# A change to a kernel

A Trainium2 kernel in raw Bass. Each change is traced through the code before it is run; then its result is given, and at the end why.

## The inputs

From the reference program:

~~~python
kernel_name = 'mk_decoder_postln_d2_seqx_r4_977c6f'
~~~

The reference program's inputs, by name, type and shape:

~~~text
x: float32 [8, 256, 512]
ctx_1024: float32 [8, 256, 256]
fside_BxSx2_0: float32 [8, 256, 2]
mask_BxS2_bf1: bool [8, 256]
L0_attn_Wq: float32 [512, 2048]
L0_attn_Wk: float32 [512, 512]
L0_attn_Wv: float32 [512, 512]
L0_attn_Wo: float32 [2048, 512]
L0_xattn_Wq: float32 [512, 2048]
L0_xattn_Wk: float32 [256, 1024]
L0_xattn_Wv: float32 [256, 1024]
L0_xattn_Wo: float32 [2048, 512]
L0_ffn_gate_w: float32 [8, 512]
L0_ffn_W: float32 [512, 512]
L0_ffn_atoms: float32 [64, 4096]
L0_ffn_expert_atom_weights: float32 [8, 64]
L0_ffn_importance: float32 [8, 4096]
L0_ffn_mask_idx: int32 [4096]
L1_attn_Wq: float32 [512, 512]
L1_attn_Wk: float32 [512, 128]
L1_attn_Wv: float32 [512, 128]
L1_attn_Wo: float32 [512, 512]
L1_xattn_Wq: float32 [512, 512]
L1_xattn_Wkv: float32 [256, 1024]
L1_xattn_Wout: float32 [512, 512]
L1_xattn_bout: float32 [512]
L1_ffn_SU_ug: float32 [512]
L1_ffn_SU_dp: float32 [2048]
L1_ffn_Wscale_ug: float32 [4096]
L1_ffn_Wscale_dp: float32 [512]
L1_ffn_W_up: float32 [2048, 512]
L1_ffn_W_gate: float32 [2048, 512]
L1_ffn_W_down: float32 [512, 2048]
~~~

## The kernel

This version passes the check below. Parts that the changes do not touch are left out, as marked.

~~~python
import numpy as np
import concourse.bass as bass
from concourse import mybir
# ... lines 4 to 9 stand in the diff
AX = mybir.AxisListType
P = 128
BATCH, SEQ, DIM = 8, 256, 512
TILES = SEQ // P
NTILE = BATCH * TILES
DC = DIM // P
# ... lines 16 to 21 stand in the diff
C_ID, C_OWN, C_BAND, C_CAUSAL, C_HAD, C_NHAD, C_COS, C_SIN, C_FREQ, C_RANK, C_BEFORE, C_SPARE, C_OWN_T, C_SLOT = (
    0, 128, 256, 512, 768, 896, 1024, 1056, 1088, 1096, 1112, 1240, 1241, 1369)
C_COLS = C_SLOT + 2 * NTILE + EXPERTS
def constants():
# ... lines 26 to 39 left out
    half = 8
# ... lines 41 to 54 left out
class Chip:
    def __init__(self, nc, ctx):
        sb = lambda name, shape, dt=FP32: ctx.enter_context(nc.sbuf_tensor(name, shape, dt))
        self.nc = nc
        self.x = sb("x_all", [P, NTILE + TILES, DIM])
# ... lines 60 to 70 stand in the diff
    def __init__(self, buf, size):
        self.buf, self.size, self.at = buf, size, 0
    def __call__(self, *shape):
        n = int(np.prod(shape))
        flat = self.buf[:, self.at:self.at + n]
        self.at += n
        assert self.at <= self.size, self.at
        names = "abcd"[:len(shape)]
        if len(shape) == 1:
            return flat
        return flat.rearrange(f"p ({' '.join(names)}) -> p {' '.join(names)}",
                              **{n_: s for n_, s in zip(names, shape)})
def clear_semaphores(nc, semaphores):
    with nc.Block() as block:
        @block.sync
        def _(sp):
            for sem in semaphores:
                sp.sem_clear(sem)
def ln_vector(dve, chip, out_banks, batch, s, it):
    for t in range(TILES):
        last = dve.tensor_tensor(chip.res[:, t, :], out_banks[t][:, :],
                                 chip.x[:, bass.ds(batch * TILES + t, 1), :], ALU.add)
    last.then_inc(s["out_read"], 1)
# ... lines 94 to 100 left out
    for _ in range(3):
# ... lines 102 to 107 left out
def ln_rows(dve, chip, batch, s):
    for t in range(TILES):
        dve.bn_stats(chip.stat[:, t, 0:6], chip.res[:, t, :])
# ... lines 111 to 115 left out
    for t in range(TILES):
        last = dve.tensor_scalar(chip.x[:, bass.ds(batch * TILES + t, 1), :], chip.res[:, t, :],
                                 chip.stat[:, t, 6:7], chip.rstd[:, t:t + 1], ALU.subtract, ALU.mult)
    last.then_inc(s["x_ready"], 1)
# ... lines 120 to 143 stand in the diff
    KVW = groups * HD
    PAIRS = H // 2
    NK, NV = groups // 2, TILES * KVW // 512
    NJ = NK + NV + PAIRS + 2 + (2 if cross else 0)
    assert NJ % 2 == 0
# ... lines 149 to 163 stand in the diff
        ctx_sb, ctxT = carve(TILES, CTX_DIM), carve(CC, SEQ)
        mask8 = carve(BATCH * SEQ // 4).bitcast(mybir.dt.uint8)
        bias, maskcol8 = carve(SEQ), carve(BATCH * TILES // 4).bitcast(mybir.dt.uint8)
        maskcol = carve(BATCH * TILES)
        mc = carve(TILES)
    kv_src = ctxT if cross else chip.xT
    KEYS = [(0, 2), (0, 2)] if cross else [(0, 1), (0, 2)]
    COL = [0, 256]
    proj = chip.bank[0:2]
    score = chip.bank[2:4]
    trans = chip.bank[4]
    obank = chip.bank[5]
    out = chip.bank[6:8]
    with c:
# ... lines 178 to 185 stand in the diff
            if cross:
                sp.dma_start(ctx_sb, ctx_dram[0, :, :].rearrange("(t p) d -> p t d", p=P)).then_inc(s["ctx_loaded"], 16)
                sp.dma_start(mask8, mask_dram.rearrange("b s -> (b s)").partition_broadcast(P)).then_inc(s["mask_loaded"], 16)
                with nc.allow_non_contiguous_dma(reason="2048 mask bytes onto the partitions"):
# ... lines 190 to 201 stand in the diff
                for j in range(2):
                    for i in range(4):
                        cc, t = 2 * j + i // 2, i % 2
                        last = pe.transpose(proj[j][:, 128 * i:128 * i + 128],
                                            chip.xs[:, t, cc * P:(cc + 1) * P], chip.ident)
# ... lines 207 to 217 stand in the diff
                    pe.wait_ge(s["ctx_loaded"], it * 16 + 16)
                    for cc in range(CC):
# ... lines 220 to 222 left out
                        last.then_inc(s["proj_ready"], 1)
                    pe.drain().then_inc(s["ctx_used"], 1)
                pe.wait_ge(w.wk_loaded, 16)
                for n in range(NK):
                    b = bank()
                    if n == 0:
                        pe.wait_ge(s["proj_copied"], it * NJ + j + 1)
                    for i in range(2):
                        g = 2 * n + i
                        for cc in range(KC):
                            last = pe.matmul(b[:, i * SEQ:(i + 1) * SEQ], wk[:, cc, g * HD:(g + 1) * HD],
                                             kv_src[:, cc, :], start=(cc == 0), stop=(cc == KC - 1))
                    last.then_inc(s["proj_ready"], 1)
                pe.wait_ge(w.wv_loaded, 16)
                for n in range(NV):
                    b = bank()
                    t, col = n % TILES, n // TILES * 512
                    for cc in range(KC):
                        last = pe.matmul(b[:, :], kv_src[:, cc, t * P:(t + 1) * P], wv[:, cc, col:col + 512],
# ... lines 242 to 255 stand in the diff
                    if h >= 2:
                        pe.wait_ge(s["masked"], it * H + h - 1)
                    g = h * groups // H
# ... lines 259 to 263 left out
                def turn(h):
                    pe.wait_ge(s["probs_ready"], it * H + h + 1)
                    if h >= 1:
                        pe.wait_ge(s["probsT_copied"], it * H + h)
# ... lines 268 to 272 left out
                def values(h):
                    pe.wait_ge(s["probsT_copied"], it * H + h + 1)
                    if h >= 1:
                        pe.wait_ge(s["heads_copied"], it * H + h)
                    g = h * groups // H
                    for k in range(TILES):
                        q0 = 0 if cross else k * P
                        last = pe.matmul(obank[:, (h % 2) * SEQ + q0:(h % 2 + 1) * SEQ], v[:, k, g * HD:(g + 1) * HD],
                                         probsT[:, h % 2, k * SEQ + q0:(k + 1) * SEQ],
                                         start=(k == 0), stop=(k == TILES - 1), skip_group_check=True)
                    last.then_inc(s["heads_ready"], 1)
                def output(h0, h1):
                    if h0 == 0:
                        pe.wait_ge(w.wo_loaded, 16)
                    pe.wait_ge(s["heads_copied"], it * H + h1)
# ... lines 288 to 291 left out
                    if h1 == H:
                        last.then_inc(s["out_ready"], 1)
                for step in range(H + 5):
# ... lines 295 to 298 left out
                    if step == H:
                        pe.wait_ge(s["xs_ready"], it + 2)
                        pe.wait_ge(s["proj_copied"], it * NJ + NJ)
# ... lines 302 to 304 left out
                    if 4 <= step < H + 4:
                        turn(step - 4)
                    if step >= 5:
                        values(step - 5)
                    if step == H + 1:
# ... lines 310 to 323 stand in the diff
                    nonlocal j
                    act.wait_ge(s["proj_ready"], it * NJ + j + 3)
                    copy(dst, proj[j % 2][:, 0:cols]).then_inc(s["proj_copied"], 1)
                    j += 1
                if cross:
                    for cc in range(CC):
                        evacuate(ctxT[:, cc, :], SEQ)
                for n in range(NK):
                    evacuate(kT[:, 2 * n:2 * n + 2, :].rearrange("p g q -> p (g q)"))
                for n in range(NV):
                    t, col = n % TILES, n // TILES * 512
                    if cross:
                        if n == 0:
                            act.wait_ge(s["bias_ready"], it + 1)
                        act.wait_ge(s["proj_ready"], it * NJ + j + 3)
                        act.activation(v[:, t, col:col + 512], proj[j % 2][:, :], ACT.Copy, scale=mc[:, t:t + 1])\
                           .then_inc(s["proj_copied"], 1)
# ... lines 341 to 343 left out
                for step in range(H + 5):
                    if step < H and step % 2 == 0:
                        evacuate(qT[:, step // 2 % 2, :])
                    if 1 <= step <= H:
                        h = step - 1
                        act.wait_ge(s["masked"], it * H + h + 1)
# ... lines 350 to 353 left out
                        last.then_inc(s["exp_ready"], 1)
                    if step == H // 2:
# ... lines 356 to 368 stand in the diff
                dve.drain()
            with dve.Fori(0, BATCH) as it:
                if cross:
# ... lines 372 to 374 left out
                    dve.tensor_scalar(bias, bias, 1.0, -LOW, ALU.subtract, ALU.mult).then_inc(s["bias_ready"], 1)
                    dve.drain()
                for step in range(H + 4):
                    if step >= 4:
                        h = step - 4
                        dve.wait_ge(s["probsT_ready"], it * H + h + 1)
                        if cross:
                            dve.tensor_copy(probsT[:, h % 2, :], trans[:, :]).then_inc(s["probsT_copied"], 1)
                        else:
                            dve.tensor_copy(probsT[:, h % 2, 0:SEQ], trans[:, 0:SEQ])
                            dve.tensor_copy(probsT[:, h % 2, SEQ + P:], trans[:, SEQ + P:])\
                               .then_inc(s["probsT_copied"], 1)
                    if step < H:
                        h = step
                        dve.wait_ge(s["scores_ready"], it * H + h + 1)
# ... lines 390 to 403 left out
                    if 1 <= step <= H:
                        h = step - 1
                        dve.wait_ge(s["exp_ready"], it * H + h + 1)
                        dve.reciprocal(inv[:, h % SLOTS, :], den[:, h % SLOTS, :])
                        dve.drain()
                        for t, (k0, nk) in enumerate(KEYS):
# ... lines 410 to 425 stand in the diff
        self.products = nc.dram_tensor("expert_products", (SLOTS_OF_TOKENS * P, DIM), FP32).ap()
# ... lines 427 to 446 stand in the diff
                .then_inc(self.set_added, 16)
            pool.wait_ge(self.set_added, 16 * (i + 1))
def start(nc, chip, x_dram, const_dram, t, atoms_dram, mix_dram, importance_dram, index_dram, load_weights):
    c = ExitStack()
    big = c.enter_context(nc.sbuf_tensor("expert_big", [P, 12288], FP32))
    carve = Carve(c.enter_context(nc.sbuf_tensor("expert_work", [P, 4096], FP32)), 4096)
    zero = t.zero[:, :]
    atoms = big[0:ATOMS, 0:NSPARSE]
    importance = big[0:EXPERTS, 4096:4096 + NSPARSE]
    same = big[:, 8192:8192 + SETS * P].rearrange("p (i s) -> p i s", i=SETS)
# ... lines 457 to 461 left out
    before = carve(SETS)
# ... lines 463 to 466 left out
    with c:
        s = {n: c.enter_context(nc.semaphore(f"{n}_e")) for n in (
# ... lines 469 to 471 left out
        c.callback(clear_semaphores, nc, list(s.values()))
        block = c.enter_context(nc.Block())
        @block.sync
        def _(sp):
            sp.dma_start(index, index_dram.rearrange("(p i) -> p i", i=SETS)).then_inc(s["index_loaded"], 16)
            sp.dma_start(mix, mix_dram).then_inc(s["mix_loaded"], 16)
            sp.dma_start(chip.const[:, :], const_dram).then_inc(s["const_loaded"], 16)
            sp.dma_start(importance, importance_dram).then_inc(s["importance_loaded"], 16)
            sp.dma_start(atoms, atoms_dram).then_inc(s["atoms_loaded"], 16)
            sp.dma_start(chip.x[:, 0:NTILE, :], x_dram.rearrange("b (t p) d -> p (b t) d", p=P)).then_inc(s["x_loaded"], 16)
            load_weights(sp)
            sp.wait_ge(s["zeros_ready"], 1)
            t.clear(sp)
            sp.wait_ge(s["x_loaded"], 16)
# ... lines 486 to 517 left out
        def _(act):
            act.wait_ge(s["mix_max"], 1)
            act.activation(mix, mix, ACT.Exp, bias=mstat[:, 1:2], accum_out=mstat[:, 2:3]).then_inc(s["mix_exp"], 1)
            act.wait_ge(s["imp_ready"], 1)
            act.activation(flat(gate), chip.bank[1][:, 0:SETS * EXPERTS], ACT.Exp, scale=-1.0)\
               .then_inc(s["imp_exp"], 1)
# ... lines 524 to 576 left out
def experts(nc, chip, t, gate_dram, w_dram):
    DVE_TILES = 8
    UNROLL = 4
    c = ExitStack()
    chip.sequence_buffers(c, "m")
    weights = c.enter_context(nc.sbuf_tensor("weights_m", [P, 26624], FP32))
    WT = weights[:, 0:DC * DIM].rearrange("p (c r) -> p c r", c=DC)
    at = DC * DIM
# ... lines 585 to 588 left out
    carve = Carve(c.enter_context(nc.sbuf_tensor("work_m", [P, 11264], FP32)), 11264)
    xT, xs = [chip.xT, carve(DC, SEQ)], [chip.xs, carve(TILES, DIM)]
    stats = carve(NTILE, 8)
    rstd, newton, variance = (carve(NTILE) for _ in range(3))
    shared = carve(2 * UNROLL * DIM)
# ... lines 594 to 600 left out
    logit, low, key, one, two, sent, place, count = (carve(NTILE, EXPERTS) for _ in range(8))
    before = carve(NTILE + 1, EXPERTS)
# ... lines 603 to 609 left out
    slot_expert_int = carve(SLOTS_OF_TOKENS).bitcast(INT32)
    tick, ticks = carve(1), carve(2 * TILES)
    rank = chip.const[:, C_RANK:C_RANK + EXPERTS].unsqueeze(1).to_broadcast([P, NTILE, EXPERTS])
# ... lines 613 to 615 left out
    wide = lambda a: a.unsqueeze(2).to_broadcast([P, NTILE, EXPERTS])
    by_tile = lambda cols: cols.rearrange("p (t e) -> p t e", t=NTILE)
    ranks, counts = (by_tile(chip.bank[1][:, i * NTILE * EXPERTS:(i + 1) * NTILE * EXPERTS]) for i in range(2))
    with c:
# ... lines 620 to 630 stand in the diff
        def _(sp):
            sp.dma_start(gate_rows, gate_dram).then_inc(s["gate_loaded"], 16)
            sp.dma_start(w_rows, w_dram.rearrange("(c p) n -> p c n", p=P)).then_inc(s["w_loaded"], 16)
            for cc in range(DC):
                if cc >= 2:
                    sp.wait_ge(s["chunk_used"], cc - 1)
# ... lines 637 to 643 stand in the diff
            with sp.Fori(1, SLOTS_OF_TOKENS // UNROLL) as it:
                for k in range(UNROLL):
                    sp.wait_ge(s["slot_turned"], it * UNROLL + k + 1 - UNROLL)
                    sp.dma_start(slot_rows[:, k, :], t.rows[bass.ds(it * (UNROLL * P) + k * P, P), :]).then_inc(slot_loaded[k], 16)
            sp.wait_ge(s["x_ready"], 2)
        @block.tensor
        def _(pe):
            def transpose_pair(pair):
                for u in range(2):
                    pe.wait_ge(s["xs_ready"], 2 * pair + u + 1)
# ... lines 654 to 686 left out
            pe.matmul(counts, chip.const[:, C_HAD:C_HAD + 1].to_broadcast([P, P]), sent, start=True, stop=True)\
              .then_inc(s["ranks_ready"], 1)
            with pe.Fori(0, BATCH // 2) as it:
                transpose_pair(it + BATCH // 2)
                for u in range(2):
                    pe.wait_ge(s["xT_copied"], 4 * it + 2 * BATCH + 2 * u + 2)
                    for tile in range(TILES):
                        pe.wait_ge(s["dense_copied"], 4 * it + 2 * u + tile + 1)
# ... lines 695 to 728 left out
        def _(act):
            copy = lambda dst, src: act.activation(dst, src, ACT.Copy)
# ... lines 731 to 784 left out
        def _(dve):
# ... lines 786 to 849 left out
            dve.tensor_copy(dest_int, dest).then_inc(s["dest_ready"], 1)
# ... lines 851 to 866 left out
            with dve.Fori(0, BATCH) as it:
                dve.wait_ge(s["dense_copied"], it * TILES + TILES + 2)
                dve.memset(tick, 0.0)
                rows = total[:, bass.ds(it * TILES, TILES), :]
# ... lines 871 to 876 left out
            with dve.Fori(1, SLOTS_OF_TOKENS // UNROLL) as it:
                for k in range(UNROLL):
                    dve.wait_ge(s["slot_done"], it * UNROLL + k + 1)
                    dve.wait_ge(stored[k], 16 * it)
                    dve.tensor_copy(product[:, k, :], out[k % 2][:, :]).then_inc(s["product_copied"], 1)
            with dve.Fori(0, BATCH // 2) as it:
                for u in range(2):
                    n = 2 * it + u
                    dve.wait_ge(back[u], 64 * it + 64)
                    dve.memset(tick, 0.0)
                    rows = [total[:, bass.ds(n * TILES + tile, 1), :] for tile in range(TILES)]
# ... lines 888 to 902 left out
            for tile in range(DVE_TILES):
                last = dve.tensor_scalar(chip.x[:, tile, :], total[:, tile, :],
                                         stats[:, tile, 6:7], rstd[:, tile:tile + 1], ALU.subtract, ALU.mult)
            last.then_inc(s["x_ready"], 1)
        @block.gpsimd
        def _(pool):
            for cc in range(DC):
                pool.wait_ge(chunk_loaded[cc % 2], 16 * (cc // 2 + 1))
                pool.tensor_copy(M[:, cc, :, 0:DIM // 2], stage[:, cc % 2, :].rearrange("p (r e) -> p e r", e=EXPERTS)[:, :, 0:DIM // 2])\
                    .then_inc(s["chunk_used2"], 1)
            pool.wait_ge(s["dest_ready"], 1)
            place_of = lambda tile, i: bass.IndirectOffsetOnAxis(ap=dest_int[:, i, tile:tile + 1].bitcast(mybir.dt.uint32), axis=0)
# ... lines 915 to 921 stand in the diff
                    pool.dma_start(t.products[bass.ds(it * (UNROLL * P) + k * P, P), :], product[:, k, :]).then_inc(stored[k], 16)
            for k in range(UNROLL):
                pool.wait_ge(stored[k], 16 * (SLOTS_OF_TOKENS // UNROLL))
            for n in range(BATCH):
                if n >= 2:
                    pool.wait_ge(returned, n - 1)
                for tile in range(TILES):
# ... lines 929 to 935 stand in the diff
        assert len(first) % 2 == 0 and len(each) % 2 == 0
        self.first, self.each = first, each
        self.name = {n: j for j, (n, _) in enumerate(each)}
        self.name_first = {n: j for j, (n, _) in enumerate(first)}
    def count(self, uses, engine):
        return sum(e == engine for _, e in uses)
    def place(self, name, batch):
        if batch is None:
# ... lines 944 to 962 left out
def rotary_tables(nc, chip, keep, fside_dram):
    NT = NTILE + TILES
    chip.rot_sin, chip.rot_cos = (keep.enter_context(nc.sbuf_tensor(n, [P, NT, HW], FP32)) for n in ("rot_sin", "rot_cos"))
    with ExitStack() as c:
        sb = lambda name, shape: c.enter_context(nc.sbuf_tensor(name, shape, FP32))
        pos = sb("pos", [P, NT, 2])
        ang, turns, red = sb("ang", [P, NT, 8]), sb("turns", [P, NT, 8]), sb("red", [P, NT, 8])
        loaded, reduced, taken = (c.enter_context(nc.semaphore(n)) for n in ("pos_loaded", "ang_reduced", "sin_taken"))
        block = c.enter_context(nc.Block())
# ... lines 972 to 976 left out
        def _(sp):
            sp.wait_ge(reduced, 1)
            with nc.allow_non_contiguous_dma(reason="two positions a token"):
                sp.dma_start(pos[:, 0:NTILE, :], fside_dram.rearrange("b (t p) a -> p (b t) a", p=P)).then_inc(loaded, 16)
        @block.scalar
        def _(act):
            for i, table in enumerate((chip.rot_sin, chip.rot_cos)):
                act.wait_ge(reduced, i + 2)
                odd = table[:, :, :].rearrange("p n (f two) -> p n f two", two=2)[:, :, :, 1]
                act.activation(odd, red[:, :, :], ACT.Sin).then_inc(taken, 1)
# ... lines 987 to 1015 left out
def attention_narrow(nc, chip, wq_dram, wk_dram, wv_dram, wo_dram, ctx_dram=None, bias_dram=None,
                     fside_dram=None):
    cross = ctx_dram is not None
    tag = "y" if cross else "c"
    KC = CC if cross else DC
    KVH = NH if cross else 8
    KW = KVH * HW
# ... lines 1023 to 1029 left out
    sb = lambda name, shape, dt=FP32: c.enter_context(nc.sbuf_tensor(f"{name}_{tag}", shape, dt))
    wq, wo = sb("wq", [P, DC, DIM]), sb("wo", [P, DC, DIM])
    wk, wv = sb("wk", [P, KC, KW]), sb("wv", [P, KC, KW])
# ... lines 1033 to 1045 left out
        ctx_sb, ctxT = sb("ctx", [P, TILES, CTX_DIM]), sb("ctxT", [P, CC, SEQ])
# ... lines 1047 to 1068 left out
    with c:
# ... lines 1070 to 1074 left out
        block = c.enter_context(nc.Block())
# ... lines 1076 to 1078 left out
        def _(sp):
            sp.dma_start(wk[:, :, :], wk_dram.rearrange("(c p) n -> p c n", p=P)).then_inc(s["wk_loaded"], 16)
            sp.dma_start(wq[:, :, :], wq_dram.rearrange("(c p) n -> p c n", p=P)).then_inc(s["wq_loaded"], 16)
            sp.dma_start(wv[:, :, :], wv_dram.rearrange("(c p) n -> p c n", p=P)).then_inc(s["wv_loaded"], 16)
            if cross:
                sp.dma_start(ctx_sb[:, :, :], ctx_dram[0, :, :].rearrange("(t p) d -> p t d", p=P))\
                  .then_inc(s["ctx_loaded"], 16)
            sp.dma_start(wo[:, :, :], wo_dram.rearrange("(c p) n -> p c n", p=P)).then_inc(s["wo_loaded"], 16)
            if cross:
                sp.dma_start(bout[:, :], bias_dram.partition_broadcast(P)).then_inc(s["bias_loaded"], 16)
                with sp.Fori(1, BATCH) as it:
                    sp.wait_ge(s["ctx_used"], it)
                    sp.dma_start(ctx_sb[:, :, :], ctx_dram[bass.ds(it, 1), :, :].rearrange("b (t p) d -> p (b t) d", p=P))\
                      .then_inc(s["ctx_loaded"], 16)
                sp.wait_ge(s["ctx_used"], BATCH)
                sp.dma_start(ctx_sb[:, :, :], ctx_dram[0, :, :].rearrange("(t p) d -> p t d", p=P))\
                  .then_inc(s["ctx_loaded"], 16)
            sp.wait_ge(s["x_ready"], BATCH)
# ... lines 1097 to 1106 left out
        def _(pe):
# ... lines 1108 to 1115 left out
            def prepare(name, batch, par):
# ... lines 1117 to 1133 left out
                elif name[0] in "qkv" and name[1] != "T":
# ... lines 1135 to 1143 left out
                    w, src, chunks = {"q": (wq, chip.xT, DC), "k": (wk, kv_src, KC), "v": (wv, kv_src, KC)}[name[0]]
                    width = DIM if name[0] == "q" else KW
# ... lines 1146 to 1192 left out
            def values(h, batch, par):
                pe.wait_ge(s["exp_ready"], batch * NH + h + 1)
                if h % 8 == 0 and h >= 16:
                    pe.wait_ge(s["heads_copied"], batch * 4 + h // 8 - 1)
                r = VW * (h % 4)
                b = hbank[h // 8 % 2]
                col = h // 4 % 2 * SEQ
                kh = h if cross else h // 4
                for k in range(TILES):
                    q0 = 0 if cross else k * P
                    last = pe.matmul(b[r:r + VW, col + q0:col + SEQ], v[:, par, k, kh, :],
                                     probsT[:, h % PTS, k * SEQ + q0:(k + 1) * SEQ],
                                     start=(k == 0), stop=(k == TILES - 1), skip_group_check=True)
                last.then_inc(s["values_ready"], 1)
                if h % 8 == 7:
                    pe.drain().then_inc(s["heads_ready"], 1)
# ... lines 1209 to 1266 left out
        def _(act):
            copy = lambda dst, src: act.activation(dst, src, ACT.Copy)
# ... lines 1269 to 1325 left out
        def _(dve):
# ... lines 1327 to 1330 left out
            def rotate(name, batch, par):
# ... lines 1332 to 1336 left out
                width = heads_ * HW
# ... lines 1338 to 1356 left out
                if q:
                    d = parts[:, t, :, :].rearrange("p h (r l w) -> p l h r w", r=2, l=2)
                    hi, lo = [d[:, 0]], [d[:, 1]]
                elif cross:
                    d = parts[:, t, :, :].rearrange("p h (l r w) -> p l h r w", r=2, l=2)
                    hi, lo = [d[:, 0]], [d[:, 1]]
                else:
                    d = flat_parts[:, 0:KVH * P].rearrange("p (h c l r w) -> p l c h r w", c=2, r=2, l=2, w=HW)
                    hi, lo = [d[:, 0, 0], d[:, 0, 1]], [d[:, 1, 0], d[:, 1, 1]]
# ... lines 1366 to 1401 left out
            def negate():
                dve.drain()
                hi, lo = neg_hl[:, :, :, 0, :], neg_hl[:, :, :, 1, :]
# ... lines 1405 to 1470 left out
INTER = 2048
MC = INTER // P
BLOCK = 2
# ... lines 1474 to 1477 left out
def hadamard_inputs(nc, chip, y_hi, y_lo, down, sign_up_dram, down_dram, scale_down_dram):
    with ExitStack() as c:
        sb = lambda name, shape: c.enter_context(nc.sbuf_tensor(name, shape, FP32))
        rows = sb("down_rows", [P, DC, INTER])
        sign, scale = sb("sign_up", [P, DC]), sb("scale_down", [P, DC])
        half, folded = sb("half_turned", [P, DC, SEQ]), sb("folded", [P, DC, SEQ])
        chip.sequence_buffers(c, "h")
        xs, xT = chip.xs, chip.xT
# ... lines 1486 to 1491 left out
        block = c.enter_context(nc.Block())
        @block.sync
        def _(sp):
            with nc.allow_non_contiguous_dma(reason="512 signs and scales onto the partitions"):
                sp.dma_start(sign[:, :], sign_up_dram.rearrange("(c p) -> p c", p=P)).then_inc(s["small_loaded"], 16)
                sp.dma_start(scale[:, :], scale_down_dram.rearrange("(c p) -> p c", p=P)).then_inc(s["small_loaded"], 16)
            for o in range(DC):
                sp.dma_start(rows[:, o, :], down_dram[o * P:(o + 1) * P, :]).then_inc(rows_loaded[o], 16)
        @block.tensor
        def _(pe):
            for b in range(BATCH + 1):
                chunks = (2 * b, 2 * b + 1) if b < BATCH else ()
# ... lines 1504 to 1535 left out
        def _(act):
            copy = lambda dst, src, **k: act.activation(dst, src, ACT.Copy, **k)
# ... lines 1538 to 1565 left out
        def _(dve):
# ... lines 1567 to 1572 left out
            def butterfly(dst, src, first, w):
                lo, hi = src[:, first:first + w], src[:, first + w:first + 2 * w]
# ... lines 1575 to 1607 left out
def hadamard_ffn(nc, chip, sign_up_dram, sign_down_dram, scale_up_dram, scale_down_dram,
                 up_dram, gate_dram, down_dram):
    with ExitStack() as c:
        sb = lambda name, shape, dt=FP32: c.enter_context(nc.sbuf_tensor(name, shape, dt))
# ... lines 1612 to 1614 left out
        rows = sb("ug_rows", [P, BLOCK, 2, DIM])
# ... lines 1616 to 1626 left out
        block = c.enter_context(nc.Block())
# ... lines 1628 to 1630 left out
        def _(sp):
# ... lines 1632 to 1635 left out
            def load(blk):
                for kind, w in enumerate((gate_dram, up_dram)):
                    src = w[bass.ds(blk * (BLOCK * P), BLOCK * P), :].rearrange("(c p) n -> p c n", p=P)
                    sp.dma_start(rows[:, :, kind, :], src).then_inc(s["rows_loaded"], 16)
# ... lines 1640 to 1724 left out
        def _(dve):
# ... lines 1726 to 1741 left out
            def pair_of_blocks(i, upper):
                for par in range(2):
# ... lines 1744 to 1759 left out
                    for g in range(NGROUP):
                        split_weights(blk + 1, 1 - par, g)
                        for m in range(BLOCK):
# ... lines 1763 to 1768 left out
                            dve.tensor_tensor(h_lo[:, g % 2, m, :], h[:, :], h_hi[:, g % 2, m, :].bitcast(FP32),
                                              ALU.subtract).then_inc(s["h_lo_ready"], 1)
# ... lines 1771 to 1777 left out
def last_norm(nc, chip, out_dram):
    NT = 4
    with ExitStack() as c:
        sb = lambda name, shape: c.enter_context(nc.sbuf_tensor(name, shape, FP32))
        stat, agg = sb("last_stat", [P, NTILE, 6]), sb("last_agg", [P, NTILE, 2])
        var, rstd, newton = sb("last_var", [P, NTILE]), sb("last_rstd", [P, NTILE]), sb("last_newton", [P, NTILE])
        done, stored = c.enter_context(nc.semaphore("rows_done")), c.enter_context(nc.semaphore("rows_stored"))
        block = c.enter_context(nc.Block())
        @block.sync
        def _(sp):
            out = out_dram.rearrange("b (t p) d -> p (b t) d", p=P)
            for i in range(NTILE // NT):
                sp.wait_ge(done, i + 1)
                sp.dma_start(out[:, i * NT:(i + 1) * NT, :], chip.x[:, i * NT:(i + 1) * NT, :]).then_inc(stored, 16)
            sp.wait_ge(stored, 16 * (NTILE // NT))
        @block.vector
        def _(dve):
            for i in range(NTILE // NT):
                r = slice(i * NT, (i + 1) * NT)
                for t in range(i * NT, (i + 1) * NT):
                    dve.bn_stats(stat[:, t, :], chip.x[:, t, :])
                dve.drain()
                for t in range(i * NT, (i + 1) * NT):
                    dve.bn_aggr(agg[:, t, :], stat[:, t, :])
                dve.drain()
                rsqrt(dve, rstd[:, r], agg[:, r, 1], var[:, r], newton[:, r])
                for t in range(i * NT, (i + 1) * NT):
                    last = dve.tensor_scalar(chip.x[:, t, :], chip.x[:, t, :], agg[:, t, 0:1], rstd[:, t:t + 1],
                                             ALU.subtract, ALU.mult)
                last.then_inc(done, 1)
def decoder(nc, x, ctx_1024, fside, mask, const, a0_wq, a0_wk, a0_wv, a0_wo, x0_wq, x0_wk, x0_wv, x0_wo,
            gate_w, ffn_w, atoms, mix, importance, mask_idx, a1_wq, a1_wk, a1_wv, a1_wo,
            x1_wq, x1_wkv, x1_wout, x1_bout, su_ug, su_dp, ws_ug, ws_dp, w_up, w_gate, w_down, out):
# ... lines 1811 to 1825 stand in the diff
        hadamard_ffn(nc, chip, su_ug, su_dp, ws_ug, ws_dp, w_up, w_gate, w_down)
        last_norm(nc, chip, out)
_INS = ['x', 'ctx_1024', 'fside_BxSx2_0', 'mask_BxS2_bf1', 'const', 'L0_attn_Wq', 'L0_attn_Wk', 'L0_attn_Wv', 'L0_attn_Wo',
# ... lines 1829 to 1845 left out
~~~

## The check

Each version is built for the chip and then run in the instruction-level simulator with its race detector on. The run must end, and the outputs must be finite and agree with the reference within bounds. A version can fail by a data race, a semaphore race, a deadlock, NaN or inf, wrong values, a read of memory that it has not written, or a refusal by the build. The simulator fills memory that was never written with NaN and refuses most reads of bytes that still belong to an earlier tile.

## Change 1, to the kernel above

~~~diff
--- before.py
+++ after.py
@@ -4,6 +4,7 @@
 from contextlib import ExitStack
 FP32 = mybir.dt.float32
 INT32 = mybir.dt.int32
+FP32R = mybir.dt.float32r
 BF16 = mybir.dt.bfloat16
 ALU = mybir.AluOpType
 ACT = mybir.ActivationFunctionType
@@ -16,6 +17,7 @@
 CTX_DIM = 256
 CC = CTX_DIM // P
 EXPERTS, ATOMS, NSPARSE = 8, 64, 4096
+SETS = NSPARSE // P
 LOW = -1e30
 FLOOR = -3e38
 EPS = 1e-5
@@ -60,11 +62,18 @@
         self.const = sb("const", [P, C_COLS])
         self.ident = self.const[:, C_ID:C_ID + P]
         self.bank = [ctx.enter_context(nc.psum_tensor(f"bank{i}", [P, 512], FP32)) for i in range(8)]
-    def sequence_buffers(self, ctx, tag):
+        ring = lambda name, n: [ctx.enter_context(nc.semaphore(f"{name}{i}")) for i in range(n)]
+        self.lo_stored, self.lo_there = ring("lo_stored", 2), ring("lo_there", 2)
+        self.products_stored, self.products_back = ring("products_stored", 4), ring("products_back", 2)
+        self.set_added, self.rows_sent = (ctx.enter_context(nc.semaphore(n)) for n in ("set_added", "rows_sent"))
+    def sequence_buffers(self, ctx, tag, shared=None):
         sb = lambda name, shape: ctx.enter_context(self.nc.sbuf_tensor(f"{name}_{tag}", shape, FP32))
         self.xs = sb("x_static", [P, TILES, DIM])
-        self.xT = sb("xT", [P, DC, SEQ])
-        self.res = sb("residual", [P, TILES, DIM])
+        if shared is None:
+            self.xT = sb("xT", [P, DC, SEQ])
+            self.res = sb("residual", [P, TILES, DIM])
+        else:
+            self.res = shared[:, 0:TILES * DIM // SEQ, :].rearrange("p a b -> p (a b)").rearrange("p (t d) -> p t d", t=TILES)
         self.stat = sb("ln_stats", [P, TILES, 8])
         self.var, self.rstd, self.newton = (sb(n, [P, TILES]) for n in ("ln_var", "ln_rstd", "ln_newton"))
 class Carve:
@@ -120,24 +129,27 @@
 QCHUNKS = 4
 class WideWeights:
     def __init__(self, nc, ctx, tag, groups, kv_chunks):
-        sb = lambda name, chunks, width: ctx.enter_context(nc.sbuf_tensor(f"{name}_{tag}", [P, chunks, width], FP32))
+        sb = lambda name, chunks, width, dt=FP32: ctx.enter_context(nc.sbuf_tensor(f"{name}_{tag}", [P, chunks, width], dt))
         self.wk, self.wv = sb("wk", kv_chunks, groups * P), sb("wv", kv_chunks, groups * P)
-        self.wq, self.wo = sb("wq", DC, 16 * P), sb("wo", 16, DIM)
-        sem = lambda name: ctx.enter_context(nc.semaphore(f"{name}_loaded_{tag}"))
-        self.wk_loaded, self.wv_loaded, self.wo_loaded = sem("wk"), sem("wv"), sem("wo")
-        self.wq_loaded = [sem(f"wq{i}") for i in range(QCHUNKS)]
-    def load(self, sp, wq_dram, wk_dram, wv_dram, wo_dram):
+        self.wq_hi, self.wo = sb("wq_hi", DC, 16 * P, FP32R), sb("wo", 16, DIM)
+        self.wq_whole = self.wo[:, :, :].rearrange("p a b -> p (a b)").rearrange("p (c n) -> p c n", c=DC)
+        sem = lambda name: ctx.enter_context(nc.semaphore(f"{name}_{tag}"))
+        self.wk_loaded, self.wv_loaded, self.wo_loaded = sem("wk_loaded"), sem("wv_loaded"), sem("wo_loaded")
+        self.wq_loaded = [sem(f"wq{i}_loaded") for i in range(QCHUNKS)]
+        self.wq_rounded = sem("wq_rounded")
+    def columns(self, i):
+        n = 16 * P // QCHUNKS
+        return slice(i * n, (i + 1) * n)
+    def load(self, sp, wq_dram, wk_dram, wv_dram):
         rows = lambda a: a.rearrange("(c p) n -> p c n", p=P)
         sp.dma_start(self.wk[:, :, :], rows(wk_dram)).then_inc(self.wk_loaded, 16)
         sp.dma_start(self.wv[:, :, :], rows(wv_dram)).then_inc(self.wv_loaded, 16)
-        n = 16 * P // QCHUNKS
         for i in range(QCHUNKS):
-            sp.dma_start(self.wq[:, :, i * n:(i + 1) * n], rows(wq_dram)[:, :, i * n:(i + 1) * n])\
+            sp.dma_start(self.wq_whole[:, :, self.columns(i)], rows(wq_dram)[:, :, self.columns(i)])\
               .then_inc(self.wq_loaded[i], 16)
-        sp.dma_start(self.wo[:, :, :], rows(wo_dram)).then_inc(self.wo_loaded, 16)
     def semaphores(self):
-        return [self.wk_loaded, self.wv_loaded, self.wo_loaded] + self.wq_loaded
-def attention_wide(nc, chip, w, groups, scale, load=None, ctx_dram=None, mask_dram=None, pool_work=None):
+        return [self.wk_loaded, self.wv_loaded, self.wo_loaded, self.wq_rounded] + self.wq_loaded
+def attention_wide(nc, chip, w, groups, scale, wo_dram, load=None, ctx_dram=None, mask_dram=None, table=None):
     H, HD = 16, 128
     cross = ctx_dram is not None
     KC = CC if cross else DC
@@ -149,15 +161,20 @@
     SLOTS = 5
     tag = "x" if cross else "s"
     c = ExitStack()
-    chip.sequence_buffers(c, tag)
-    wk, wv, wq, wo = w.wk, w.wv, w.wq, w.wo
-    carve = Carve(c.enter_context(nc.sbuf_tensor(f"work_{tag}", [P, 14848], FP32)), 14848)
+    x_parts = [c.enter_context(nc.sbuf_tensor(f"xT_{n}_{tag}", [P, DC, SEQ], FP32R)) for n in ("hi", "lo")]
+    x_hi, x_lo = x_parts
+    wq_lo = [c.enter_context(nc.sbuf_tensor(f"wq_lo{i}_{tag}", [P, DC, 2 * HD], FP32R)) for i in range(2)]
+    wq_lo_dram = nc.dram_tensor(f"wq_lo_{tag}", (H // 2, P, DC, 2 * HD), FP32R).ap()
+    wk, wv, wo = w.wk, w.wv, w.wo
+    WORK = 14848 if cross else 10880
+    carve = Carve(c.enter_context(nc.sbuf_tensor(f"work_{tag}", [P, WORK], FP32)), WORK)
     qT = carve(2, 512)
     kT = carve(groups, SEQ)
     v = carve(TILES, KVW)
     probs = carve(SLOTS, 2 * SEQ)
     probsT = carve(2, 2 * SEQ)
     oT = carve(H, SEQ)
+    chip.sequence_buffers(c, tag, oT if cross else None)
     mx, neg, den, inv = carve(SLOTS, 2), carve(SLOTS, 2), carve(SLOTS, 2), carve(SLOTS, 2)
     tick = carve(1)
     if cross:
@@ -178,8 +195,13 @@
         s = {n: c.enter_context(nc.semaphore(f"{n}_{tag}")) for n in (
             "xs_ready", "proj_ready", "proj_copied",
             "scores_ready", "masked", "exp_ready", "probs_ready", "probsT_ready",
-            "probsT_copied", "heads_ready", "heads_copied", "out_ready", "x_ready", "out_read", "ctx_loaded", "ctx_used", "mask_loaded", "bias_ready")}
-        c.callback(clear_semaphores, nc, list(s.values()) + w.semaphores())
+            "probsT_copied", "heads_ready", "heads_copied", "out_ready", "x_ready", "out_read", "ctx_loaded", "ctx_used", "mask_loaded", "bias_ready",
+            "x_lo_ready")}
+        lo_made = [c.enter_context(nc.semaphore(f"lo_made{i}_{tag}")) for i in range(2)]
+        lo_stored, lo_there = chip.lo_stored, chip.lo_there
+        c.callback(clear_semaphores, nc, list(s.values()) + lo_made + lo_stored + lo_there + w.semaphores())
+        def queries_done(it, pair):
+            return it * NJ + (NJ - 2 - PAIRS) + pair + 3
         block = c.enter_context(nc.Block())
         @block.sync
         def _(sp):
@@ -190,12 +212,46 @@
                     sp.dma_start(maskcol8, mask_dram.rearrange("b (t p) -> p (b t)", p=P)).then_inc(s["mask_loaded"], 16)
             if load:
                 w.load(sp, *load)
+            for slot in range(2):
+                sp.wait_ge(lo_made[slot], PAIRS // 2)
+            sp.dma_start(wo[:, :, :], wo_dram.rearrange("(c p) n -> p c n", p=P)).then_inc(w.wo_loaded, 16)
+            if table:
+                table.clear_rows(sp)
             if cross:
                 with sp.Fori(1, BATCH) as it:
                     sp.wait_ge(s["ctx_used"], it)
                     sp.dma_start(ctx_sb, ctx_dram[bass.ds(it, 1), :, :].rearrange("b (t p) d -> p (b t) d", p=P))\
                       .then_inc(s["ctx_loaded"], 16)
             sp.wait_ge(s["x_ready"], BATCH)
+        @block.gpsimd
+        def _(pool):
+            for pair in range(PAIRS):
+                cols, slot = slice(2 * pair * HD, 2 * (pair + 1) * HD), pair % 2
+                whole, hi = w.wq_whole[:, :, cols], w.wq_hi[:, :, cols]
+                if pair % (PAIRS // QCHUNKS) == 0:
+                    pool.wait_ge(w.wq_loaded[pair * QCHUNKS // PAIRS], 16)
+                pool.tensor_copy(hi, whole).then_inc(w.wq_rounded, 1)
+                pool.wait_ge(w.wq_rounded, pair + 1)
+                if pair >= 2:
+                    pool.wait_ge(s["proj_ready"], queries_done(0, pair - 2))
+                    pool.wait_ge(lo_stored[slot], 16 * (pair // 2))
+                pool.tensor_tensor(wq_lo[slot][:, :, :], whole, hi.bitcast(FP32), ALU.subtract).then_inc(lo_made[slot], 1)
+                pool.wait_ge(lo_made[slot], pair // 2 + 1)
+                pool.dma_start(wq_lo_dram[pair, :, :, :], wq_lo[slot][:, :, :]).then_inc(lo_stored[slot], 16)
+            for slot in range(2):
+                pool.wait_ge(lo_stored[slot], 16 * (PAIRS // 2))
+            def read_back(it, sets):
+                for pair in range(PAIRS):
+                    pool.wait_ge(s["proj_ready"], queries_done(it, pair - 2) if pair >= 2 else queries_done(it - 1, pair + PAIRS - 2))
+                    pool.dma_start(wq_lo[pair % 2][:, :, :], wq_lo_dram[pair, :, :, :]).then_inc(lo_there[pair % 2], 16)
+                    if sets:
+                        n = (it - 1) * PAIRS + pair
+                        table.add_sets(pool, range(sets * n, sets * (n + 1)))
+            WITH_SETS = 2 if table else 0
+            for it in range(1, BATCH):
+                read_back(it, SETS // (WITH_SETS * PAIRS) if it <= WITH_SETS else 0)
+            for slot in range(2):
+                pool.wait_ge(lo_there[slot], 16 * (PAIRS // 2) * (BATCH - 1))
         @block.tensor
         def _(pe):
             def transpose_x():
@@ -207,11 +263,13 @@
                     last.then_inc(s["proj_ready"], 1)
             pe.wait_ge(s["xs_ready"], 1)
             transpose_x()
-            with pe.Fori(0, BATCH) as it:
+            def sequence(it):
                 j = 0
                 def bank():
                     nonlocal j
                     pe.wait_ge(s["proj_copied"], it * NJ + j + 1)
+                    if j < 2:
+                        pe.wait_ge(s["x_lo_ready"], 2 * it + j + 1)
                     j += 1
                     return proj[(j - 1) % 2]
                 if cross:
@@ -242,14 +300,20 @@
                                          start=(cc == 0), stop=(cc == KC - 1))
                     last.then_inc(s["proj_ready"], 1)
                 def query(pair):
-                    if pair % (PAIRS // QCHUNKS) == 0:
-                        pe.wait_ge(w.wq_loaded[pair * QCHUNKS // PAIRS], 16)
+                    if isinstance(it, int):
+                        pe.wait_ge(lo_made[pair % 2], pair // 2 + 1)
+                    else:
+                        pe.wait_ge(lo_there[pair % 2], (it - 1) * (16 * (PAIRS // 2)) + 16 * (pair // 2 + 1))
                     b = bank()
                     for i in range(2):
                         h = 2 * pair + i
-                        for cc in range(DC):
-                            last = pe.matmul(b[:, i * SEQ:(i + 1) * SEQ], wq[:, cc, h * HD:(h + 1) * HD],
-                                             chip.xT[:, cc, :], start=(cc == 0), stop=(cc == DC - 1))
+                        n = 0
+                        hi, lo = w.wq_hi[:, :, h * HD:(h + 1) * HD], wq_lo[pair % 2][:, :, i * HD:(i + 1) * HD]
+                        for wq, x in ((hi, x_hi), (hi, x_lo), (lo, x_hi)):
+                            for cc in range(DC):
+                                last = pe.matmul(b[:, i * SEQ:(i + 1) * SEQ], wq[:, cc, :],
+                                                 x[:, cc, :], start=(n == 0), stop=(n == 3 * DC - 1))
+                                n += 1
                     last.then_inc(s["proj_ready"], 1)
                 def scores(h):
                     pe.wait_ge(s["proj_copied"], it * NJ + (NJ - 2 - PAIRS) + h // 2 + 3)
@@ -310,14 +374,20 @@
                         output(6, 12)
                 output(12, H)
                 assert j == NJ
+            sequence(0)
+            with pe.Fori(1, BATCH) as it:
+                sequence(it)
         @block.scalar
         def _(act):
             copy = lambda dst, src: act.activation(dst, src, ACT.Copy)
-            xt_half = lambda i: chip.xT[:, 2 * i:2 * i + 2, :].rearrange("p c q -> p (c q)")
+            def take_x(i):
+                half = lambda a: a[:, 2 * i:2 * i + 2, :].rearrange("p c q -> p (c q)")
+                last = copy(half(x_hi), proj[i][:, :])
+                return last if cross else copy(half(chip.xT), proj[i][:, :])
             copy(chip.xs[:, :, :], chip.x[:, 0:TILES, :]).then_inc(s["xs_ready"], 1)
             for i in range(2):
                 act.wait_ge(s["proj_ready"], i + 1)
-                copy(xt_half(i), proj[i][:, :]).then_inc(s["proj_copied"], 1)
+                take_x(i).then_inc(s["proj_copied"], 1)
             with act.Fori(0, BATCH) as it:
                 j = 0
                 def evacuate(dst, cols=512):
@@ -356,13 +426,22 @@
                         copy(chip.xs[:, :, :], chip.x[:, bass.ds(it * TILES + TILES, TILES), :]).then_inc(s["xs_ready"], 1)
                     if step == H:
                         for i in range(2):
-                            evacuate(xt_half(i))
+                            act.wait_ge(s["proj_ready"], it * NJ + j + 3)
+                            take_x(i).then_inc(s["proj_copied"], 1)
+                            j += 1
                     if step >= 5:
                         h = step - 5
                         act.wait_ge(s["heads_ready"], it * H + h + 1)
                         copy(oT[:, h, :], obank[:, (h % 2) * SEQ:(h % 2 + 1) * SEQ]).then_inc(s["heads_copied"], 1)
         @block.vector
         def _(dve):
+            def take_x_lo(n):
+                for i in range(2):
+                    dve.wait_ge(s["proj_copied"], n * NJ + i + 1)
+                    half = lambda a: a[:, 2 * i:2 * i + 2, :].rearrange("p c q -> p (c q)")
+                    dve.tensor_tensor(half(x_lo), proj[i][:, :], half(x_hi).bitcast(FP32), ALU.subtract)\
+                       .then_inc(s["x_lo_ready"], 1)
+            take_x_lo(0)
             if cross:
                 dve.wait_ge(s["mask_loaded"], 32)
                 dve.tensor_copy(maskcol, maskcol8)
@@ -410,16 +489,15 @@
                             pr = probs[:, h % SLOTS, COL[t]:COL[t] + nk * P]
                             last = dve.tensor_scalar(pr, pr, inv[:, h % SLOTS, t:t + 1], None, ALU.mult)
                         last.then_inc(s["probs_ready"], 1)
+                    if step == H:
+                        take_x_lo(it + 1)
                 dve.wait_ge(s["out_ready"], it + 1)
                 ln_vector(dve, chip, out, it, s, it)
-        if pool_work:
-            block.gpsimd(pool_work)
-SETS = NSPARSE // P
 TABLE_ROWS = DIM * DIM + P
 SLOTS_OF_TOKENS = 2 * NTILE + EXPERTS
 ZERO_PARTS = 16
 class ExpertTable:
-    def __init__(self, nc, ctx):
+    def __init__(self, nc, chip, ctx):
         sb = lambda name, width, dt: ctx.enter_context(nc.sbuf_tensor(name, [P, width], dt))
         self.table = nc.dram_tensor("expert_table", (TABLE_ROWS, EXPERTS), FP32).ap()
         self.rows = nc.dram_tensor("expert_rows", (SLOTS_OF_TOKENS * P, DIM), FP32).ap()
@@ -427,20 +505,24 @@
         self.zero = sb("table_zero", DIM * DIM * EXPERTS // ZERO_PARTS // P, FP32)
         self.dest = sb("table_dest", SETS, INT32)
         self.summed = sb("table_summed", SETS * EXPERTS, FP32)
-        self.table_clear, self.set_added = (ctx.enter_context(nc.semaphore(n)) for n in ("table_clear", "set_added"))
-        ctx.callback(clear_semaphores, nc, [self.table_clear, self.set_added])
+        self.set_added = chip.set_added
+        self.table_clear, self.rows_clear = (ctx.enter_context(nc.semaphore(n)) for n in ("table_clear", "rows_clear"))
+        ctx.callback(clear_semaphores, nc, [self.table_clear, self.rows_clear])
     def clear(self, sp):
         part = DIM * DIM // ZERO_PARTS
         for i in range(ZERO_PARTS):
             sp.dma_start(self.table[i * part:(i + 1) * part, :].rearrange("(p n) e -> p (n e)", p=P), self.zero[:, :])\
               .then_inc(self.table_clear, 16)
         sp.dma_start(self.table[ZERO_PARTS * part:, :], self.zero[:, 0:EXPERTS]).then_inc(self.table_clear, 16)
+    def clear_rows(self, sp):
         for i in range(0, SLOTS_OF_TOKENS, 2):
             sp.dma_start(self.rows[i * P:(i + 2) * P, :].rearrange("(p n) d -> p (n d)", p=P), self.zero[:, 0:2 * DIM])\
-              .then_inc(self.table_clear, 16)
-    def add_sets(self, pool):
-        pool.wait_ge(self.table_clear, 16 * (ZERO_PARTS + 1 + SLOTS_OF_TOKENS // 2))
-        for i in range(SETS):
+              .then_inc(self.rows_clear, 16)
+    def add_sets(self, pool, sets):
+        if 0 in sets:
+            pool.wait_ge(self.table_clear, 16 * (ZERO_PARTS + 1))
+            pool.wait_ge(self.rows_clear, 16 * (SLOTS_OF_TOKENS // 2))
+        for i in sets:
             pool.indirect_dma_start(
                 out=self.table, out_offset=bass.IndirectOffsetOnAxis(ap=self.dest[:, i:i + 1].bitcast(mybir.dt.uint32), axis=0),
                 in_=self.summed[:, i * EXPERTS:(i + 1) * EXPERTS], in_offset=None, compute_op=ALU.add)\
@@ -620,11 +702,11 @@
         s = {n: c.enter_context(nc.semaphore(f"{n}_m")) for n in (
             "w_loaded", "gate_loaded", "chunk_used", "chunk_used2", "wT_ready", "wT_copied", "xs_ready",
             "xT_ready", "xT_copied", "logits_ready", "logits_read", "margin_ready", "exp_ready", "sent_ready",
-            "ranks_ready", "dest_ready", "slots_known", "rows_sent", "dense_ready", "dense_copied", "slot_turned",
+            "ranks_ready", "dest_ready", "slots_known", "dense_ready", "dense_copied", "slot_turned",
             "slot_copied", "slot_done", "product_copied", "stats_ready", "x_ready")}
         ring = lambda name, n: [c.enter_context(nc.semaphore(f"{name}{i}_m")) for i in range(n)]
-        chunk_loaded, slot_loaded, stored, back = (
-            ring("chunk_loaded", 2), ring("slot_loaded", UNROLL), ring("stored", UNROLL), ring("back", 2))
+        chunk_loaded, slot_loaded = ring("chunk_loaded", 2), ring("slot_loaded", UNROLL)
+        stored, back = chip.products_stored, chip.products_back
         returned = c.enter_context(nc.semaphore("returned_m"))
         block = c.enter_context(nc.Block())
         @block.sync
@@ -637,7 +719,7 @@
                     sp.wait_ge(s["chunk_used2"], cc - 1)
                 sp.dma_start(stage[:, cc % 2, :], t.table[cc * P * DIM:(cc + 1) * P * DIM, :].rearrange("(p r) e -> p (r e)", p=P))\
                   .then_inc(chunk_loaded[cc % 2], 16)
-            sp.wait_ge(s["rows_sent"], 16 * 2 * NTILE)
+            sp.wait_ge(chip.rows_sent, 16 * 2 * NTILE)
             sp.wait_ge(s["wT_copied"], DC + 1)
             for k in range(UNROLL):
                 sp.dma_start(slot_rows[:, k, :], t.rows[k * P:(k + 1) * P, :]).then_inc(slot_loaded[k], 16)
@@ -915,7 +997,7 @@
             for tile in range(NTILE):
                 for i in range(2):
                     pool.indirect_dma_start(out=t.rows, out_offset=place_of(tile, i), in_=chip.x[:, tile, :], in_offset=None)\
-                        .then_inc(s["rows_sent"], 16)
+                        .then_inc(chip.rows_sent, 16)
             with pool.Fori(0, SLOTS_OF_TOKENS // UNROLL) as it:
                 for k in range(UNROLL):
                     pool.wait_ge(s["product_copied"], it * UNROLL + k + 3)
@@ -929,7 +1011,6 @@
                     for i in range(2):
                         pool.indirect_dma_start(out=fetched[:, n % 2, tile, i, :], out_offset=None, in_=t.products,
                                                 in_offset=place_of(TILES * n + tile, i)).then_inc(back[n % 2], 16)
-FP32R = mybir.dt.float32r
 NH, HW, VW = 32, 16, 32
 class Uses:
     def __init__(self, first, each):
@@ -1811,15 +1892,15 @@
     with ExitStack() as ctx:
         chip = Chip(nc, ctx)
         with ExitStack() as c:
-            table = ExpertTable(nc, c)
+            table = ExpertTable(nc, chip, c)
             weights = WideWeights(nc, c, "s", 4, DC)
             start(nc, chip, x, const, table, atoms, mix, importance, mask_idx,
-                  lambda sp: weights.load(sp, a0_wq, a0_wk, a0_wv, a0_wo))
-            attention_wide(nc, chip, weights, 4, 1 / 128, pool_work=table.add_sets)
+                  lambda sp: weights.load(sp, a0_wq, a0_wk, a0_wv))
+            attention_wide(nc, chip, weights, 4, 1 / 128, a0_wo, table=table)
         with ExitStack() as c:
             weights = WideWeights(nc, c, "x", 8, CC)
             attention_wide(nc, chip, weights, 8, float(np.float32(1) / np.sqrt(np.float32(128))),
-                           (x0_wq, x0_wk, x0_wv, x0_wo), ctx_1024, mask)
+                           x0_wo, (x0_wq, x0_wk, x0_wv), ctx_1024, mask)
         experts(nc, chip, table, gate_w, ffn_w)
         attention_narrow(nc, chip, a1_wq, a1_wk, a1_wv, a1_wo)
         attention_narrow(nc, chip, x1_wq, x1_wkv[:, 0:DIM], x1_wkv[:, DIM:], x1_wout, ctx_1024, x1_bout, fside)
~~~

### Trace

1. Hunks in order.
 - Imports and `SETS`: moved up.
 - `Chip`: ten long-lived semaphores (`lo_stored`, `lo_there`, `products_stored`, `products_back`, `set_added`, `rows_sent`). `sequence_buffers` takes `shared`, which turns `res` into a view and omits `xT`.
 - `WideWeights`: `wq_hi` (FP32R), `wq_whole` as a view of `wo`, `wq_rounded`; `wo` leaves `load`.
 - `attention_wide` set-up: `x_hi`, `x_lo`, two `wq_lo` slots, `wq_lo_dram`, a smaller `WORK`, `x_lo_ready`, `lo_made`.
 - SP: late `wo` load and `clear_rows`. Pool: new program.
 - PE: `sequence(0)` peeled, three-product queries, a wait in `bank()`. ACT: `take_x`. DVE: `take_x_lo`.
 - `ExpertTable`: `rows_clear`, `add_sets(pool, sets)`. `experts`: semaphores taken from `chip`. `decoder`: new arguments.

2. Does it fit? `x_all` takes 18·512·4 = 36864 B and `const` 5636, so 42500 in all.
 - Self: table 5248, weights 8192+8192+32768+32768 = 81920, x parts 8192, `wq_lo` 8192, work 43520, sequence buffers 12376. The sum is 201948.
 - Cross: 42500+81920+16384+59392+4184 = 204380.
 - The Trainium skill gives about 208 KiB usable, 212992 B. Both fit, with more than 8 KiB free.
 - Self carve: 1024+1024+1024+2560+1024+4096+40+1 = 10793 ≤ 10880. Cross carve: 14655 ≤ 14848.

3. Does `wo` overwrite `wq_whole` too early? SP waits `lo_made[slot] >= PAIRS // 2` = 4 on both slots. Each increment rides on the `tensor_tensor` that reads `whole`, and the `tensor_copy` of the same pair was waited for first through `wq_rounded`. All eight column ranges are therefore consumed before the DMA.
 Could that wait deadlock? Pair 7 needs `queries_done(0, 5)`. PE's first output needs `wo_loaded`, and the printed `output(6, 12)` stands at step 17. The place of `output(0, 6)` is in left-out lines. Nothing printed puts it before the last query at step 14; the three hidden lines under `step == H` are the ones with room for it.

4. Pool counts. In self, NK=2, NV=2, PAIRS=8 and NJ=14. `queries_done(it, pair)` = it·14+4+pair+3. PE has made 2 initial increments, then it·14, then 4 K/V jobs, then pair+1 queries: the same number. In cross NJ=20 with 10 jobs ahead, and 10+pair+3 agrees again.
 Pair 0 needs no slot wait. Pair 2 waits for query 0 and `lo_stored[0] >= 16`. Pair 7 waits for query 5 and `lo_stored[1] >= 48`. Overwriting `wq_lo` thus follows both its readers, PE and the store DMA.

5. Read-back. All stores are confirmed by `lo_stored >= 64` on each slot before any DRAM read. For it=1, pair 0 waits `queries_done(0, 6)`, the last user of slot 0. Pair 7 waits `queries_done(1, 5)`.
 PE waits `lo_there[slot] >= (it-1)*64 + 16*(pair//2+1)`: 16 first, 448 at it=7, pair 6. Can two DMAs fill one count? The next DMA on a slot is issued only after the query that waited for the preceding one, so no.

6. Are the FP32R transfers legal? The Trainium skill's DMA page says a float32r destination always casts, and that casts need the GpSimd queue. Both directions are `pool.dma_start`, so that rule is met. Pool's operands are all in SBUF. DVE's subtraction has one PSUM input. `x_hi`, `x_lo`, `wq_hi` and `wq_lo` are all written under FP32R before a matmul reads them, so each operand has an FP32R producer.

7. The x halves. ACT writes `x_hi[i]`, then in self `xT`, and the increment rides on the last copy. DVE waits `n*NJ+i+1`: for n=0 that is 1 and 2. For n=1, ACT's count is 2+12+i+1 = 15+i, and the wait is 14+i+1: equal. For n=8 the wait is 113, which the last trip also supplies.
 May PE overwrite the bank while DVE reads it? `bank()` for j=0,1 waits `x_lo_ready >= 2*it+j+1`, so proj[0] and proj[1] are each held until DVE has finished. ACT and DVE never share the bank either, since DVE follows `proj_copied`.

8. Are x parts overwritten under readers? ACT's rewrite at step 16 waits `proj_ready` for the new transposes, which PE issues after all queries; the skill's TensorE page has matmuls complete in program order. DVE's earlier read of `x_hi` is ordered through PE's `x_lo_ready` waits. `x_lo` gets the same chain through ACT's `proj_copied`.

9. Does `take_x_lo(it + 1)` at DVE step 16 block? It follows `probs_ready` for h=15. ACT step 16 does its exp for h=15 first (masked at DVE step 15), then needs PE's transposes. Those need `xs_ready` from ACT step 8, `proj_copied` of it·NJ+NJ, and `scores(15)`, whose masked wait is h−1 = 14, met at DVE step 13.
 DVE's own step-16 wait on `probsT_ready` for h=12 is met by `turn(12)`, which needs `probs_ready` 13 and `probsT_copied` 12, both earlier. No cycle forms.

10. `res` over `oT` in cross. The view covers `oT[:, 0:4]`, 1024 floats reshaped to [2, 512]. DVE writes it only after `out_ready`, which the last output matmul raises. In the next trip ACT writes `oT[:, 0]` after `heads_ready`, which needs PE's `values`, which needs DVE's new `probsT_copied`. That DVE copy comes after `ln_vector` and after the `dve.drain()` at the head of the cross iteration. The alias is ordered. `chip.xT` is not touched in cross: `kv_src` is `ctxT` and `take_x` returns early.

11. Expert table. 32 sets over 2·8 pairs gives 2 each: n=0 covers 0,1 and n=15 covers 30,31. The waits are 16·17 on `table_clear` and 16·20 on `rows_clear`, matching 17 and 20 DMAs. `zero` has 1024 columns, which covers `0:2*DIM`, and it lives outside the attention stack. SP issues `clear_rows` before Pool's wait needs it.

12. Semaphore reuse. `lo_made`, `lo_stored`, `lo_there`, `x_lo_ready` and the weight semaphores are cleared in the exit callback, and Pool has waited for the final `lo_there` of 16·4·7 = 448. `products_*`, `rows_sent` and `set_added` serve one phase each and need no clear. Argument order in both `attention_wide` calls matches the signature.

13. Values. hi·hi + hi·lo + lo·hi drops only lo·lo, and each half starts at n=0 and stops at n=11. The second half's start clears bits of a finished group, which keeps its data.

14. Forecast: no fault is met in the printed lines. The riskiest new access is the late `wo` load over `wq_whole`, closed by `sp.wait_ge(lo_made[slot], PAIRS // 2)`. Next is the reuse of proj banks, closed by the `x_lo_ready` wait in `bank()`. What remains is a builder rule on FP32R use that the Trainium skill does not state. A pass is expected.

Verdict before the run: it passes the check (chance of passing: 80 in 100).

### Result

The version failed with a semaphore race.

~~~text
SemaphoreRace: Pool (I-4327) drains, which waits for semaphore $100 lo_stored0 to reach 128, the software DGE's count for the DMAs it queued on it, but the semaphore is at 64 after being decremented or cleared without a dma_reset: on hardware Pool is still waiting (dma_reset the semaphore before clearing it).
~~~

## Trying a fix

Pool's drain wants 128 on `lo_stored0`, the software DGE's own total. The self phase queues PAIRS/2 = 4 stores on it, 4·16 = 64, and the cross phase queues 4 more, giving 128. Between the phases the new `c.callback(clear_semaphores, ...)` includes `lo_stored`, so SP's `sem_clear` zeroes the semaphore while the DGE's total stays, and the cross stores bring it only to 64. `lo_there` has the same slip: each phase adds 4·7·16 = 448, so the total would be 896 against 448. One repair leaves Pool-queued DMA semaphores uncleared, yet gives the cross phase waits that start from zero. Dropping the clear alone would let cross waits pass on old counts. A separate pair of each per phase supplies both without touching any wait arithmetic.

~~~diff
--- before.py
+++ after.py
@@ -64,5 +64,5 @@
         self.bank = [ctx.enter_context(nc.psum_tensor(f"bank{i}", [P, 512], FP32)) for i in range(8)]
         ring = lambda name, n: [ctx.enter_context(nc.semaphore(f"{name}{i}")) for i in range(n)]
-        self.lo_stored, self.lo_there = ring("lo_stored", 2), ring("lo_there", 2)
+        self.lo_stored, self.lo_there = ring("lo_stored", 4), ring("lo_there", 4)
         self.products_stored, self.products_back = ring("products_stored", 4), ring("products_back", 2)
         self.set_added, self.rows_sent = (ctx.enter_context(nc.semaphore(n)) for n in ("set_added", "rows_sent"))
@@ -199,6 +199,7 @@
             "x_lo_ready")}
         lo_made = [c.enter_context(nc.semaphore(f"lo_made{i}_{tag}")) for i in range(2)]
-        lo_stored, lo_there = chip.lo_stored, chip.lo_there
-        c.callback(clear_semaphores, nc, list(s.values()) + lo_made + lo_stored + lo_there + w.semaphores())
+        own = slice(2, 4) if cross else slice(0, 2)
+        lo_stored, lo_there = chip.lo_stored[own], chip.lo_there[own]
+        c.callback(clear_semaphores, nc, list(s.values()) + lo_made + w.semaphores())
         def queries_done(it, pair):
             return it * NJ + (NJ - 2 - PAIRS) + pair + 3
~~~

Each `lo_stored` semaphore now ends at 64 and each `lo_there` at 448, equal to what Pool queued on it, and none is cleared. Both phases start from zero, so every printed wait keeps its meaning. `set_added`, `rows_sent` and the `products` rings already serve one phase uncleared. The cost is four more long-lived semaphores. The remaining risk is a fault in the later phases, which this failure may have hidden. Chance of passing: 86 in 100.

The patched version passed the check.

The run confirms that, with a separate pair per phase and no clear of them, the check passes; later phases hid no further fault. The patched version was not run on a chip. The patch cures the mismatch, keeps the whole change and adds no wait, giving up four more semaphores. The try leaves these semaphores uncleared; the message also allows a clear that a `dma_reset` precedes, and that repair was not run. Its two hunks were run only together, so the `lo_there` half is not proven by itself.

## Why change 1 failed

The deciding rule comes from the message: a semaphore counted by the software DGE, if Pool-issued DMAs use it again, needs `dma_reset` before it is cleared. The Trainium skill's DMA page asks for a DMA semaphore that is 0 at first use, which a clear alone seems to satisfy. Before the change the `lo_*` rings did not exist, and no printed line counted on `set_added` again after its clear. By the message a chip's Pool would still be waiting; no chip run is shown.

The trace in hindsight. Step 12 went wrong: "cleared in the exit callback, and Pool has waited for the final `lo_there`". It took a finished wait plus a `sem_clear` as sufficient, and never asked what the software DGE itself remembers of a semaphore used in two calls. The trace had the figures at hand, the `lo_stored` total in step 5 and the `lo_there` total in step 12, but took each for one call only.

The diff carried a hint. It moves `set_added`, `rows_sent`, `products_stored` and `products_back`, all incremented by Pool DMAs, into `Chip`, and drops `set_added` from its clear; of the semaphores put into `Chip`, only the `lo_*` rings stand on a printed clear list and are used again.

The kernel before the change also cleared `set_added` and passed; why the checker accepted that clear is not shown.

Step 1 also miscounts: the new semaphores in `Chip` are twelve, not ten (2 + 2 + 4 + 2 + 1 + 1), which has no bearing on the fault. The space sums in step 2 and the `proj_ready` counts in step 4 hold on recount.

To carry over. When a change puts a semaphore on Pool-issued DMAs and uses it in more than one phase, look for a `sem_clear` between the phases with no `dma_reset`, and compare the total queued by Pool with the value left in the semaphore.
